# A change to a kernel

A Trainium2 kernel in raw Bass. Each change is traced through the code before it is run; then its result is given, and at the end why.

## The inputs

From the reference program:

~~~python
kernel_name = 'mk_macaron_d1_jaxref_r2_50e679'
~~~

The reference program's inputs, by name, type and shape:

~~~text
L0_attn_x: float32 [4, 4096, 512]
L0_attn_qkv_w: float32 [1536, 512]
L0_attn_qkv_b: float32 [1536]
L0_attn_rpb: float32 [16, 25]
L0_attn_proj_w: float32 [512, 512]
L0_attn_proj_b: float32 [512]
L0_ffn_weight: float32 [512, 512]
L0_ffn_bias: float32 [512]
~~~

## The kernel

This version passes the check below. Parts that the changes do not touch are left out, as marked.

~~~python
from contextlib import ExitStack
import concourse.bass as bass
from concourse import mybir
ALU = mybir.AluOpType
ACT = mybir.ActivationFunctionType
AX = mybir.AxisListType
F32 = mybir.dt.float32
F16 = mybir.dt.float16
BF16 = mybir.dt.bfloat16
F8 = mybir.dt.float8e4
I32 = mybir.dt.int32
RMAX = bass.bass_isa.ReduceOp.max
P = 128
C = 512
KC = C // P
BATCH, LENGTH = 4, 4096
TOKENS = BATCH * LENGTH
GROUP = 512
SUB = GROUP // P
GROUPS = TOKENS // GROUP
GROUPS_PER_BATCH = LENGTH // GROUP
BLOCK = 32
BLOCKS = SUB * C // BLOCK
FP6_MAX = 7.5
# ... lines 25 to 28 left out
CHUNK = 32
# ... lines 30 to 36 left out
LN_STEPS = 8
LN_UP = 2.0 ** 11
W_UP = 2.0 ** 14
P_UP = 2.0 ** 14
FP8_UP = 2.0 ** 6
TIE = 2.0 ** -27
PARTS = ((0, 0), (0, 1), (1, 0))
class Turn:
    def __init__(self, h, u, U=2):
        self.h, self.u, self.U = h, u, U
    def back(self, k):
        v = self.u - k
        return Turn(self.h + v // self.U, v % self.U, self.U)
# ... lines 50 to 52 left out
    def within(self, count):
        return not isinstance(self.h, int) or 0 <= self.n < count
def need(eng, sem, count):
    if not isinstance(count, int) or count > 0:
        eng.wait_ge(sem, count)
def take(eng, s):
    eng.sem_inc(s["passed"], 1)
def steps(eng, U, first, last, end, body):
    for h in range(first):
        for u in range(U):
            body(Turn(h, u, U))
    with eng.Fori(first, last) as h:
        for u in range(U):
            body(Turn(h, u, U))
    for n in range(U * last, end):
        body(Turn(n // U, n % U, U))
class Consts:
    pass
def setup(nc, ctx, wctx, k, ins, scratch):
    def keep(name, shape, dt, c=None):
        return (c or ctx).enter_context(nc.sbuf_tensor(name, shape, dt))
    k.ident = keep("ident", [P, P], F16)
# ... lines 75 to 80 stand in the diff
    k.qk_bias = keep("qk_bias", [P, 8], F32)
    k.sc = keep("sc", [P, 16], F32)
    k.tie = keep("tie", [P, 1], F32)
    k.minus_half = keep("minus_half", [P, SUB], F32)
    k.window_bias = keep("window_bias", [P, 3, KC, 2, WIN], F32)
    k.w_qkv = keep("w_qkv", [P, 2, KC, 3 * C], F16, wctx)
    k.D_FFN, k.S_KV, k.S_Q, k.D_S, k.D_PROJ = (k.sc[:, i:i + 1] for i in range(5))
    with ExitStack() as tmp:
        def sb(name, shape, dt):
            return tmp.enter_context(nc.sbuf_tensor(name, shape, dt))
        def sem(name):
            return tmp.enter_context(nc.semaphore(name))
# ... lines 93 to 96 left out
        brow = sb("brow", [1, C], F32)
        bhi = sb("bhi", [1, 3, C], BF16)
        am = sb("am", [P, BLOCKS], F32)
# ... lines 100 to 108 left out
        hi = sb("hi_w", [P, 5, KC, C], F16)
        lo = sb("lo_w", [P, 5, KC, C], F16)
# ... lines 111 to 114 left out
        s2 = sb("s2", [P, 8], F32)
# ... lines 116 to 119 left out
        t_hi = tmp.enter_context(nc.psum_tensor("t_hi_w", [P, 2, KC, C], F16))
        t_lo = tmp.enter_context(nc.psum_tensor("t_lo_w", [P, 2, KC, C], F16))
        in_ffn, in_qkv, in_proj = sem("in_ffn"), sem("in_qkv"), sem("in_proj")
        in_bias, in_rpb, in_rows = sem("in_bias"), sem("in_rpb"), sem("in_rows")
        padded, wb_spread = sem("padded"), sem("wb_spread")
        pool_step, dve_step, act_step = sem("pool_step"), sem("dve_step"), sem("act_step")
        rpb_zero, wb_masked, maxed = sem("rpb_zero"), sem("wb_masked"), sem("maxed")
        ident_done, zero_done = sem("ident_done"), sem("zero_done")
        div_done, near_done, ffn_done = sem("div_done"), sem("near_done"), sem("ffn_done")
        w_scaled, lo_ffn = sem("w_scaled"), sem("lo_ffn")
        local_max, scaled, hi_done, lo_done = sem("local_max"), sem("scaled"), sem("hi_done"), sem("lo_done")
        turned, out_hi, out_lo, rows_done = sem("turned_w"), sem("out_hi"), sem("out_lo"), sem("rows_done")
# ... lines 132 to 135 left out
        NM = len(matrices)
        with nc.Block() as block:
            @block.sync
            def _(sp):
                sp.dma_start(raw_ffn[:], ins["ffn_w"].rearrange("(o p) i -> p o i", p=P)).then_inc(in_ffn, 16)
                sp.dma_start(raw_qkv[:], ins["qkv_w"].rearrange("(o p) i -> p o i", p=P)).then_inc(in_qkv, 16)
                sp.dma_start(raw_proj[:], ins["proj_w"].rearrange("(o p) i -> p o i", p=P)).then_inc(in_proj, 16)
                with nc.allow_non_contiguous_dma("biases, once"):
                    sp.dma_start(qb[:], ins["qkv_b"].rearrange("(o p) -> p o", p=P)).then_inc(in_bias, 16)
                row = ins["qkv_b"].rearrange("(a n) -> a n", a=1)[:, 2 * C:3 * C]
# ... lines 146 to 152 stand in the diff
                        sp.dma_start(raw_rpb[q:q + 1, :, q:q + 2 * K - 1],
                                     ins["rpb"].rearrange("(a h) j -> a h j", a=1)).then_inc(in_rpb, 16)
                    sp.wait_ge(zero_done, 1)
                    for part in range(2):
                        for at in (0, NS + TOKENS):
                            sp.dma_start(scratch["k"][part, :, :, at:at + NS].rearrange("g p c -> p g c"),
                                         zeros[:, 0:KC * NS].rearrange("p (g c) -> p g c", g=KC)).then_inc(padded, 16)
                            sp.dma_start(scratch["v"][part, at:at + NS, :], zeros[0:NS, :]).then_inc(padded, 16)
                    sp.wait_ge(wb_masked, 1)
                    for h in range(HG):
# ... lines 163 to 166 left out
                for part in range(3):
                    sp.dma_start(k.bias_ffn[part:part + 1, :], bhi[:, part, :]).then_inc(in_rows, 16)
# ... lines 169 to 171 left out
            def _(pool):
                done = [0]
                def link(op):
                    done[0] += 1
                    op.then_inc(pool_step, 1)
                    pool.wait_ge(pool_step, done[0])
# ... lines 178 to 207 left out
            def _(dve):
                done = [0]
                def link(op):
                    done[0] += 1
                    op.then_inc(dve_step, 1)
                    dve.wait_ge(dve_step, done[0])
                bw = [P, BLOCKS, BLOCK]
# ... lines 215 to 246 left out
                for i, w in ((1, raw_qkv), (2, raw_proj)):
                    dve.tensor_reduce(out=mx[:, i:i + 1], in_=w[:].rearrange("p o i -> p (o i)"), axis=AX.X, op=ALU.max,
                                      apply_absolute_value=True)
                dve.tensor_reduce(out=mx[:, 3:4], in_=qb[:], axis=AX.X, op=ALU.max,
                                  apply_absolute_value=True).then_inc(local_max, 1)
# ... lines 252 to 258 left out
                ts = dve.tensor_scalar
                ts(s2[:, 0:4], inv[:], W_UP, None, ALU.mult).then_inc(scaled, 1)
# ... lines 261 to 267 left out
                dve.tensor_tensor(out=blocks(fw), in0=blocks(r_near[:]), in1=wsc[:].unsqueeze(2).to_broadcast(bw),
                                  op=ALU.mult).then_inc(ffn_done, 1)
                dve.wait_ge(hi_done, NM)
                dve.scalar_tensor_tensor(out=lo[:, NM - 1], in0=raw_ffn[:], scalar=s2[:, 0:1], in1=hi[:, NM - 1],
                                         op0=ALU.mult, op1=ALU.subtract).then_inc(lo_ffn, 1)
                dve.wait_ge(scaled, 1)
                ts(k.D_FFN, e2[:, 0:1], 0.5 / (W_UP * LN_UP), None, ALU.mult)
                link(ts(s2[:, 4:5], inv[:, 0:1], W_UP * LN_UP, None, ALU.mult))
                link(ts(s2[:, 5:6], s2[:, 3:4], float(HEAD_DIM) ** -0.5, None, ALU.mult))
                link(ts(s2[:, 7:8], e2[:, 3:4], 1.0 / W_UP, None, ALU.mult))
                link(dve.scalar_tensor_tensor(out=k.S_KV, in0=e2[:, 1:2], scalar=1.0 / (W_UP * LN_UP), in1=s2[:, 3:4],
                                              op0=ALU.mult, op1=ALU.mult))
                ts(k.S_Q, k.S_KV, float(HEAD_DIM) ** -0.5, None, ALU.mult)
                dve.tensor_tensor(out=k.D_S, in0=s2[:, 7:8], in1=s2[:, 7:8], op=ALU.mult)
                dve.scalar_tensor_tensor(out=k.D_PROJ, in0=e2[:, 2:3], scalar=1.0 / W_UP, in1=s2[:, 7:8],
                                         op0=ALU.mult, op1=ALU.mult)
# ... lines 284 to 290 stand in the diff
                        link(dve.tensor_tensor(out=brow[:], in0=brow[:], in1=bhi[:, part, :], op=ALU.subtract))
                dve.engine_nop().then_inc(rows_done, 1)
                dve.wait_ge(wb_spread, 3 * HG * 16)
                for e, variants in enumerate(((1, 0), (0, 0), (0, 2))):
                    for j, v in enumerate(variants):
                        dve.tensor_copy(k.window_bias[:, e, :, j, :], wb[:, v])
                for c, (w, i, dst) in enumerate(matrices):
                    dve.wait_ge(turned, 2 * c + 2)
                    dve.tensor_copy(dst[1], t_lo[:, c % 2]).then_inc(out_lo, 1)
            @block.scalar
            def _(act):
                act.wait_ge(div_done, 1)
                act.activation(q_near[:], y[:], ACT.Copy, scale=1.0 / FP8_UP, saturate=False).then_inc(near_done, 1)
                act.wait_ge(ident_done, 1)
                act.activation(q_low[:], y[:], ACT.Identity, bias=k.tie[:, 0:1], scale=1.0 / FP8_UP,
                               saturate=False).then_inc(near_done, 1)
                act.wait_ge(scaled, 1)
                for c, (w, i, dst) in enumerate(matrices):
                    if c < NM - 1:
                        act.activation(w, w, ACT.Copy, scale=s2[:, i:i + 1]).then_inc(w_scaled, 1)
                        act.wait_ge(w_scaled, c + 1)
                        act.copy(hi[:, c], w).then_inc(hi_done, 1)
                    else:
                        act.wait_ge(ffn_done, 1)
                        act.activation(hi[:, c], w, ACT.Copy, scale=s2[:, i:i + 1]).then_inc(hi_done, 1)
                for c, (w, i, dst) in enumerate(matrices):
                    act.wait_ge(turned, 2 * c + 1)
                    act.copy(dst[0], t_hi[:, c % 2]).then_inc(out_hi, 1)
            @block.tensor
            def _(pe):
                pe.wait_ge(ident_done, 1)
                for c in range(NM):
                    if c < NM - 1:
                        pe.wait_ge(lo_done, c + 1)
# ... lines 325 to 333 left out
def layer_norm_stats(pool, k, sems, t, mv, stat, up):
    ve, r, sq, rn, nb = (stat[:, i] for i in range(5))
    chain, count = sems["chain"], t.n * LN_STEPS
    def link(i, op):
        op.then_inc(chain, 1)
        pool.wait_ge(chain, count + i)
        take(pool, sems)
    tt, ts = pool.tensor_tensor, pool.tensor_scalar
    link(1, ts(ve, mv[:, :, 1], LN_EPS, None, ALU.add))
    link(2, tt(out=r, in0=ve, in1=k.minus_half[:], op=ALU.pow))
    link(3, tt(out=sq, in0=r, in1=r, op=ALU.mult))
    link(4, tt(out=sq, in0=sq, in1=ve, op=ALU.mult))
    link(5, ts(sq, sq, -0.5 * up, 1.5 * up, ALU.mult, ALU.add))
    link(6, tt(out=rn, in0=sq, in1=r, op=ALU.mult))
    link(7, tt(out=nb, in0=mv[:, :, 0], in1=rn, op=ALU.mult))
    link(8, ts(nb, nb, -1.0, None, ALU.mult))
def ffn_phase(nc, k, tag, src, dst):
    RING = 8
    src_v = src.rearrange("(t p s) c -> p t (s c)", p=P, s=SUB)
    dst_v = dst.rearrange("(t p s) c -> p t (s c)", p=P, s=SUB)
    W = SUB * C
    LAG_LN, LAG_Q, LAG_LO, LAG_T, LAG_MM, LAG_OUT = range(1, 7)
    with ExitStack() as ctx:
        def sb(name, shape, dt):
            return ctx.enter_context(nc.sbuf_tensor(tag + name, shape, dt))
        def sem(name):
            return ctx.enter_context(nc.semaphore(tag + name))
        xr = sb("x_ring", [P, RING * W], F32)
        xn = sb("xn", [P, 2, W], F32)
        q8 = sb("q8", [P, 2, W], F8)
        xd = sb("xd", [P, 2, W], F32)
        hi = sb("hi", [P, 2, W], F16)
        lo = sb("lo", [P, 2, W], F16)
        hi_t = sb("hi_t", [P, 2, KC, GROUP], F16)
        lo_t = sb("lo_t", [P, 2, KC, GROUP], F16)
        bst = sb("bst", [P, 2, SUB, 6], F32)
        mv = sb("mv", [P, 2, SUB, 2], F32)
        stat = sb("stat", [P, 2, 5, SUB], F32)
        am = sb("am", [P, 2, BLOCKS], F32)
        scale = sb("scale", [P, 2, BLOCKS], F32)
        scale_up = sb("scale_up", [P, 2, BLOCKS], F32)
        rscale = sb("rscale", [P, 2, BLOCKS], F32)
        t_hi = ctx.enter_context(nc.psum_tensor(tag + "t_hi", [P, KC, GROUP], F16))
        t_lo = ctx.enter_context(nc.psum_tensor(tag + "t_lo", [P, KC, GROUP], F16))
        acc = ctx.enter_context(nc.psum_tensor(tag + "acc", [P, SUB, C], F32))
        loaded = [sem(f"loaded{i}") for i in range(2)]
        stored = [sem(f"stored{i}") for i in range(2)]
# ... lines 381 to 386 left out
        blocks = lambda t: t.rearrange("p (b c) -> p b c", c=BLOCK)
        bw = [P, BLOCKS, BLOCK]
        def run(eng, body):
            steps(eng, 2, RING // 2 + 1, GROUPS // 2, GROUPS + LAG_OUT, body)
        with nc.Block() as block:
            @block.sync
            def _(sp):
                def body(t):
                    if t.within(GROUPS):
                        need(sp, s["averaged"], t.n - 1)
                        u = t.back(RING)
                        if u.within(GROUPS):
                            need(sp, stored[u.u], 16 * (u.h + 1))
                        sp.dma_start(xr[:, slot(t)], src_v[:, bass.ds(t.n, 1), :]).then_inc(loaded[t.u], 16)
                    u = t.back(LAG_OUT)
                    if u.within(GROUPS):
                        need(sp, s["summed"], SUB * (u.n + 1))
                        sp.dma_start(dst_v[:, bass.ds(u.n, 1), :], xr[:, slot(u)]).then_inc(stored[u.u], 16)
# ... lines 405 to 443 left out
                        dve.tensor_copy(lo_t[:, u.u], t_lo[:]).then_inc(s["lo_out"], 1)
# ... lines 445 to 454 left out
            def _(act):
                def body(t):
                    u = t.back(LAG_LN)
                    if u.within(GROUPS):
# ... lines 459 to 461 left out
                        for i in range(SUB):
                            op = act.activation(xn[:, u.u, i * C:(i + 1) * C], xr[:, sub_at(u, i)], ACT.Identity,
                                                bias=stat[:, u.u, 4, i:i + 1], scale=stat[:, u.u, 3, i:i + 1])
# ... lines 465 to 471 left out
                    if u.within(GROUPS):
                        need(act, s["divided"], u.n + 1)
                        take(act, s)
                        act.activation(q8[:, u.u], xn[:, u.u], ACT.Identity, bias=k.tie[:, 0:1], scale=1.0 / FP8_UP,
                                       saturate=False).then_inc(s["rounded"], 1)
# ... lines 477 to 481 left out
            def _(pool):
                def body(t):
                    u = t.back(LAG_Q)
                    if u.within(GROUPS):
                        need(pool, s["scales"], u.n + 1)
                        x = blocks(xn[:, u.u])
                        pool.tensor_tensor(out=x, in0=x, in1=rscale[:, u.u].unsqueeze(2).to_broadcast(bw),
                                           op=ALU.mult).then_inc(s["divided"], 1)
                    u = t.back(LAG_LO)
                    if u.within(GROUPS):
                        need(pool, s["hi_done"], u.n + 1)
                        need(pool, s["turned_lo"], u.n - 1)
                        pool.tensor_tensor(out=lo[:, u.u], in0=xd[:, u.u], in1=hi[:, u.u],
                                           op=ALU.subtract).then_inc(s["lo_done"], 1)
                    u = t
                    if u.within(GROUPS):
                        need(pool, s["averaged"], u.n + 1)
                        take(pool, s)
                        layer_norm_stats(pool, k, s, u, mv[:, u.u], stat[:, u.u], 1.0)
                run(pool, body)
            @block.tensor
            def _(pe):
                def body(t):
                    u = t.back(LAG_T)
                    if u.within(GROUPS):
                        for x, dst, ready, free, done in ((hi, t_hi, "hi_done", "hi_out", "turned_hi"),
# ... lines 508 to 514 left out
                            op.then_inc(s[done], 1)
                    u = t.back(LAG_MM)
                    if u.within(GROUPS):
                        need(pe, s["hi_out"], u.n + 1)
                        need(pe, s["lo_out"], u.n + 1)
                        for i in range(SUB):
                            need(pe, s["summed"], (u.n - 1) * SUB + i + 1)
                            for kc in range(KC):
                                for a, b in PARTS:
                                    pe.matmul(acc[:, i], (hi_t, lo_t)[a][:, u.u, kc, i * P:(i + 1) * P],
                                              k.w_ffn[:, b, kc, :], start=(kc == 0 and (a, b) == (0, 0)), stop=False)
# ... lines 526 to 714 stand in the diff
    dst_v = dst.rearrange("(n p) c -> p n c", p=P)
    UG = GROUP // P
    U = 2 * UG
    LAG_S, LAG_N, LAG_P, LAG_T, LAG_PV, LAG_C, LAG_OUT = range(1, 8)
    CHUNKS = P // CHUNK
    ROWS = PAIRS * KC * 2
    HALF = ROWS // PAIRS
    with ExitStack() as ctx:
        def sb(name, shape, dt):
            return ctx.enter_context(nc.sbuf_tensor("att_" + name, shape, dt))
        def ps(name, shape, dt):
            return ctx.enter_context(nc.psum_tensor("att_" + name, shape, dt))
        def sem(name):
            return ctx.enter_context(nc.semaphore("att_" + name))
# ... lines 729 to 739 left out
        ctx_f = sb("ctx", [P, 2, KC, P], F32)
        ctx_t = [sb(f"ctx_t_{part}", [P, 2, KC, P], F16) for part in ("hi", "lo")]
# ... lines 742 to 745 left out
        q_loaded = [sem(f"q_loaded{i}") for i in range(2)]
        k_loaded = [sem(f"k_loaded{i}") for i in range(2)]
        v_loaded = [sem(f"v_loaded{i}") for i in range(2)]
        x_loaded = [sem(f"x_loaded{i}") for i in range(2)]
        stored = [sem(f"stored{i}") for i in range(2)]
# ... lines 751 to 758 left out
        with nc.Block() as block:
            @block.sync
            def _(sp):
# ... lines 762 to 773 left out
                def body(t):
                    queries_and_keys(t)
                    u = t.back(1)
                    if u.within(GROUPS):
                        need(sp, s["weighted"], (u.n - 1) * UG)
                        sp.wait_ge(s["v_zero"], 2)
                        for part, at in ((0, 0), (0, WIN), (1, 0)):
                            rows = scratch["v"][part, bass.ds(u.n * GROUP, GROUP + 2 * NS), :]
                            windows = bass.AP(rows.tensor, rows.offset, [[C, WIN], [CHUNK * C, GROUP // CHUNK], [1, C]])
                            sp.dma_start(vals[at:at + WIN, u.u, :, part, :], windows).then_inc(v_loaded[u.u], 16)
                    u = t.back(3)
                    if u.within(GROUPS):
                        need(sp, s["summed"], (u.n + 1) * UG)
                        sp.dma_start(dst_v[:, bass.ds(u.n * UG, UG), :], x[:, u.u]).then_inc(stored[u.u], 16)
                    u = t.back(1)
                    if u.within(GROUPS):
                        need(sp, stored[u.u], 16 * u.h)
                        sp.dma_start(x[:, u.u], src_v[:, bass.ds(u.n * UG, UG), :]).then_inc(x_loaded[u.u], 16)
# ... lines 792 to 932 left out
            def _(pe):
# ... lines 934 to 950 left out
                def transposes(u, pair):
                    if pair == 0:
                        need(pe, s["p_lo"], u.n + 1)
                        need(pe, s["out_second"], u.n)
                    else:
                        need(pe, s["out_first"], u.n + 1)
                    for r in range(HALF):
                        op = pe.transpose(t_ps[:, r], prob[:, u.u % 2, pair * HALF + r], k.ident[:])
                    op.then_inc(s["turned"], 1)
# ... lines 960 to 982 left out
                def body(t):
                    w, v, o = t.back(LAG_T), t.back(LAG_PV), t.back(LAG_OUT)
                    if w.within(UNITS):
                        transposes(w, 0)
                    if o.within(UNITS):
                        project(o)
                    if w.within(UNITS):
                        transposes(w, 1)
                    if t.within(UNITS):
                        scores(t)
                    if v.within(UNITS):
                        weigh(v)
                run(pe, body)
def program(nc, x, qkv_w, qkv_b, rpb, proj_w, proj_b, ffn_w, ffn_b, out):
    x = x.rearrange("b l c -> (b l) c")
    out = out.rearrange("b l c -> (b l) c")
    x1 = nc.dram_tensor("x_after_ffn", [TOKENS, C], F32).ap()
    x2 = nc.dram_tensor("x_after_attention", [TOKENS, C], F32).ap()
    scratch = {
        "q": nc.dram_tensor("q_parts", [2, P, KC * TOKENS], F16).ap(),
        "k": nc.dram_tensor("k_parts", [2, KC, P, TOKENS + 2 * NS], F16).ap(),
        "v": nc.dram_tensor("v_parts", [2, TOKENS + 2 * NS, C], F16).ap(),
    }
    ins = dict(qkv_w=qkv_w, qkv_b=qkv_b, rpb=rpb, proj_w=proj_w, proj_b=proj_b, ffn_w=ffn_w, ffn_b=ffn_b)
    k = Consts()
# ... lines 1008 to 1017 stand in the diff
def kernel(**inputs):
    import numpy as np
    import concourse.bacc as bacc
    from concourse.bass_utils import run_bass_kernel_spmd
    nc = bacc.Bacc("TRN2", target_bir_lowering=False, num_devices=1)
    arrays, args = {}, []
    for name in _INS:
        a = np.ascontiguousarray(inputs[name])
        arrays[f"in_{name}"] = a
        args.append(nc.dram_tensor(f"in_{name}", a.shape, mybir.dt.from_np(a.dtype), kind="ExternalInput").ap())
    shape, dtype = _OUT
# ... lines 1029 to 1031 left out
~~~

## The check

Each version is built for the chip and then run in the instruction-level simulator with its race detector on. The run must end, and the outputs must be finite and agree with the reference within bounds. A version can fail by a data race, a semaphore race, a deadlock, NaN or inf, wrong values, a read of memory that it has not written, or a refusal by the build. The simulator fills memory that was never written with NaN and refuses most reads of bytes that still belong to an earlier tile.

## Change 1, to the kernel above

~~~diff
--- before.py
+++ after.py
@@ -75,6 +75,7 @@
     k.w_ffn = keep("w_ffn", [P, 2, KC, C], F16)
     k.w_proj = keep("w_proj", [P, 2, KC, C], F16)
     k.bias_ffn = keep("bias_ffn", [3, C], BF16)
+    k.half_bias = keep("half_bias", [P, C], F32)
     k.bias_proj = keep("bias_proj", [P, C], F32)
     k.ones = keep("ones", [3, P], BF16)
     k.v_bias = keep("v_bias", [P, C], F32)
@@ -146,7 +147,8 @@
                 sp.dma_start(k.v_bias[:], row.to_broadcast([P, C])).then_inc(in_bias, 16)
                 row = ins["proj_b"].rearrange("(a n) -> a n", a=1)
                 sp.dma_start(k.bias_proj[:], row.to_broadcast([P, C])).then_inc(in_bias, 16)
-                sp.dma_start(brow[:], ins["ffn_b"].rearrange("(a n) -> a n", a=1)).then_inc(in_bias, 16)
+                row = ins["ffn_b"].rearrange("(a n) -> a n", a=1)
+                sp.dma_start(k.half_bias[:], row.to_broadcast([P, C])).then_inc(in_bias, 16)
                 sp.wait_ge(rpb_zero, 1)
                 with nc.allow_non_contiguous_dma("relative position bias, once"):
                     for q in range(CHUNK):
@@ -284,7 +286,8 @@
                 ts(k.qk_bias[:, 0:KC], qb[:, 0:KC], s2[:, 5:6], None, ALU.mult)
                 ts(k.qk_bias[:, KC:2 * KC], qb[:, KC:2 * KC], s2[:, 3:4], None, ALU.mult)
                 ts(k.v_bias[:], k.v_bias[:], s2[:, 3:4], None, ALU.mult)
-                link(ts(brow[:], brow[:], s2[0:1, 4:5], None, ALU.mult))
+                link(ts(brow[:], k.half_bias[0:1, :], s2[0:1, 4:5], None, ALU.mult))
+                link(ts(k.half_bias[:], k.half_bias[:], 0.5, None, ALU.mult))
                 for part in range(3):
                     link(dve.tensor_copy(bhi[:, part, :], brow[:]))
                     if part < 2:
@@ -526,189 +529,308 @@
                             pe.matmul(acc[:, i], k.ones[:], k.bias_ffn[:], start=False,
                                       stop=True).then_inc(s["multiplied"], 1)
                 run(pe, body)
-def qkv_phase(nc, k, src, scratch):
-    src_v = src.rearrange("(n p) c -> p n c", p=P)
+def ffn_qkv_phase(nc, k, src, dst, scratch):
+    U = 4
     NB = 3 * KC
     RING = 4
     ACT_BLOCKS = 2 * KC
+    MID = NB - 2
     W = SUB * C
-    LEAD, TAIL = 3, 3
+    src_v = src.rearrange("(t s p) c -> p t s c", p=P, s=SUB)
+    dst_v = dst.rearrange("(t s p) c -> p t s c", p=P, s=SUB)
     with ExitStack() as ctx:
         def sb(name, shape, dt):
-            return ctx.enter_context(nc.sbuf_tensor("qkv_" + name, shape, dt))
+            return ctx.enter_context(nc.sbuf_tensor("fq_" + name, shape, dt))
         def sem(name):
-            return ctx.enter_context(nc.semaphore("qkv_" + name))
-        x = sb("x", [P, 2, SUB, C], F32)
-        xn = sb("xn", [P, 2, W], F32)
-        hi = sb("hi", [P, 2, W], F16)
-        lo = sb("lo", [P, 2, W], F16)
-        hi_t = sb("hi_t", [P, 2, KC, GROUP], F16)
-        lo_t = sb("lo_t", [P, 2, KC, GROUP], F16)
-        bst = sb("bst", [P, 2, SUB, 6], F32)
-        mv = sb("mv", [P, 2, SUB, 2], F32)
-        stat = sb("stat", [P, 2, 5, SUB], F32)
+            return ctx.enter_context(nc.semaphore("fq_" + name))
+        x = sb("x", [P, U, SUB, C], F32)
+        xn = sb("xn", [P, W], F32)
+        q8 = sb("q8", [P, W], F8)
+        xd = sb("xd", [P, W], F32)
+        yn = sb("yn", [P, W], F32)
+        hi, lo, hi_t, lo_t = (sb(n, [P, W], F16) for n in ("f_hi", "f_lo", "f_hi_t", "f_lo_t"))
+        y_hi, y_lo, y_hi_t, y_lo_t = (sb(n, [P, W], F16) for n in ("y_hi", "y_lo", "y_hi_t", "y_lo_t"))
+        bst, bst_y = (sb(n, [P, 2, SUB, 6], F32) for n in ("bst", "bst_y"))
+        mv, mv_y = (sb(n, [P, 2, SUB, 2], F32) for n in ("mv", "mv_y"))
+        stat, stat_y = (sb(n, [P, 2, 5, SUB], F32) for n in ("stat", "stat_y"))
+        am, scale, scale_up, rscale = (sb(n, [P, 2, BLOCKS], F32) for n in ("am", "scale", "scale_up", "rscale"))
         val = sb("val", [P, RING, C], F32)
-        out = [sb(f"out_{part}", [P, 2, NB, C], F16) for part in ("hi", "lo")]
-        t_hi = ctx.enter_context(nc.psum_tensor("qkv_t_hi", [P, KC, GROUP], F16))
-        t_lo = ctx.enter_context(nc.psum_tensor("qkv_t_lo", [P, KC, GROUP], F16))
-        acc = ctx.enter_context(nc.psum_tensor("qkv_acc", [P, RING, C], F32))
-        loaded = [sem(f"loaded{i}") for i in range(2)]
-        stored = [sem(f"stored{i}") for i in range(2)]
-        names = ("chain", "passed", "stats", "averaged", "ln_done", "hi_done", "lo_done", "turned_hi",
-                 "turned_lo", "hi_out", "lo_out", "multiplied", "qk_val", "v_val", "out_hi", "out_lo")
+        out = [sb(f"out_{part}", [P, NB, C], F16) for part in ("hi", "lo")]
+        t_hi = ctx.enter_context(nc.psum_tensor("fq_t_hi", [P, KC, GROUP], F16))
+        t_lo = ctx.enter_context(nc.psum_tensor("fq_t_lo", [P, KC, GROUP], F16))
+        acc = ctx.enter_context(nc.psum_tensor("fq_acc", [P, RING, C], F32))
+        loaded = [sem(f"loaded{i}") for i in range(U)]
+        stored = [sem(f"stored{i}") for i in range(U)]
+        out_stored = [sem(f"{n}_stored") for n in "qkv"]
+        names = ("chain", "passed", "stats", "averaged", "ln_done", "absmaxed", "floored", "scales", "divided", "rounded",
+                 "dequantised", "hi_done", "lo_done", "turned_hi", "turned_lo", "hi_out", "lo_out", "x_biased", "ffn_done",
+                 "summed", "y_chain", "y_stats", "y_averaged", "y_ln_done", "y_hi_done", "y_lo_done", "y_turned_hi",
+                 "y_turned_lo", "y_hi_out", "y_lo_out", "multiplied", "qk_val", "v_val", "out_hi", "out_lo")
         s = {n: sem(n) for n in names}
-        STORES = 6 * 16
+        ln_y = {"chain": s["y_chain"], "passed": s["passed"]}
+        blocks = lambda t: t.rearrange("p (b c) -> p b c", c=BLOCK)
+        flat = lambda t: t.rearrange("p s c -> p (s c)")
+        channels_first = lambda t: t[:].rearrange("p (g n) -> p g n", g=KC)
+        bw = [P, BLOCKS, BLOCK]
         def run(eng, body):
-            steps(eng, 2, LEAD, GROUPS // 2, GROUPS + TAIL, body)
-        def val_done(eng, u, b):
-            if b < ACT_BLOCKS:
-                need(eng, s["qk_val"], u.n * ACT_BLOCKS + b + 1)
-            else:
-                need(eng, s["v_val"], u.n * SUB + b - ACT_BLOCKS + 1)
+            steps(eng, U, 1, GROUPS // U, GROUPS + 3, body)
+        def place_free(eng, u, b):
+            if b % KC == 0:
+                need(eng, out_stored[b // KC], 2 * 16 * u.n)
         with nc.Block() as block:
             @block.sync
             def _(sp):
                 def body(t):
                     if t.within(GROUPS):
-                        need(sp, s["ln_done"], t.n - 1)
-                        sp.dma_start(x[:, t.u], src_v[:, bass.ds(t.n * SUB, SUB), :]).then_inc(loaded[t.u], 16)
+                        need(sp, stored[t.u], 16 * t.h)
+                        take(sp, s)
+                        need(sp, s["y_ln_done"], t.n - U + 1)
+                        sp.dma_start(x[:, t.u], src_v[:, bass.ds(t.n, 1)].rearrange("p t s c -> p (t s) c")).then_inc(
+                            loaded[t.u], 16)
+                    u = t.back(2)
+                    if u.within(GROUPS):
+                        need(sp, s["summed"], SUB * (u.n + 1))
+                        sp.dma_start(dst_v[:, bass.ds(u.n, 1)].rearrange("p t s c -> p (t s) c"), x[:, u.u]).then_inc(
+                            stored[u.u], 16)
                     u = t.back(3)
                     if u.within(GROUPS):
                         need(sp, s["out_lo"], NB * u.n + KC)
                         for part in range(2):
                             sp.dma_start(scratch["q"][part, :, bass.ds(u.n * KC * GROUP, KC * GROUP)],
-                                         out[part][:, u.u, 0:KC, :].rearrange("p g c -> p (g c)")).then_inc(stored[u.u], 16)
+                                         out[part][:, 0:KC, :].rearrange("p g c -> p (g c)")).then_inc(out_stored[0], 16)
                         need(sp, s["out_lo"], NB * u.n + 2 * KC)
                         for part in range(2):
                             sp.dma_start(scratch["k"][part, :, :, bass.ds(u.n * GROUP + NS, GROUP)].rearrange("g p c -> p g c"),
-                                         out[part][:, u.u, KC:2 * KC, :]).then_inc(stored[u.u], 16)
+                                         out[part][:, KC:2 * KC, :]).then_inc(out_stored[1], 16)
                         need(sp, s["out_lo"], NB * (u.n + 1))
                         for part in range(2):
                             sp.dma_start(scratch["v"][part, bass.ds(u.n * GROUP + NS, GROUP), :].rearrange("(s p) c -> p s c", p=P),
-                                         out[part][:, u.u, 2 * KC:NB, :]).then_inc(stored[u.u], 16)
+                                         out[part][:, 2 * KC:NB, :]).then_inc(out_stored[2], 16)
                 run(sp, body)
-                for i in range(2):
-                    sp.wait_ge(stored[i], STORES * GROUPS // 2)
+                for i in range(U):
+                    sp.wait_ge(stored[i], 16 * GROUPS // U)
+                for i in range(3):
+                    sp.wait_ge(out_stored[i], 2 * 16 * GROUPS)
             @block.vector
             def _(dve):
-                def statistics(u):
-                    dve.wait_ge(loaded[u.u], 16 * (u.h + 1))
+                def statistics(u, part, mean, done, whole):
                     for i in range(SUB):
-                        op = dve.bn_stats(out=bst[:, u.u, i], in_=x[:, u.u, i])
-                    op.then_inc(s["stats"], 1)
-                    need(dve, s["stats"], u.n + 1)
+                        op = dve.bn_stats(out=part[:, u.u % 2, i], in_=x[:, u.u, i])
+                    op.then_inc(s[done], 1)
+                    need(dve, s[done], u.n + 1)
                     take(dve, s)
                     for i in range(SUB):
-                        op = dve.bn_aggr(out=mv[:, u.u, i], in_=bst[:, u.u, i])
-                    op.then_inc(s["averaged"], 1)
-                def body(t):
-                    u = t.back(2)
-                    if u.within(GROUPS):
-                        need(dve, s["turned_lo"], u.n + 1)
-                        need(dve, s["multiplied"], (u.n - 1) * NB)
-                        dve.tensor_copy(lo_t[:, u.u], t_lo[:]).then_inc(s["lo_out"], 1)
-                    u = t.back(3)
-                    if not u.within(GROUPS):
-                        if t.within(GROUPS):
-                            statistics(t)
-                        return
-                    need(dve, stored[u.u], STORES * u.h)
-                    for b in range(NB):
-                        if b == KC and t.within(GROUPS):
-                            statistics(t)
-                        if b >= ACT_BLOCKS:
-                            need(dve, s["multiplied"], u.n * NB + b + 1)
-                            need(dve, s["out_lo"], u.n * NB + b - RING + 1)
-                            need(dve, s["out_hi"], u.n * NB + b - RING + 1)
-                            dve.scalar_tensor_tensor(out=val[:, b % RING], in0=acc[:, b % RING], scalar=k.S_KV, in1=k.v_bias[:],
-                                                     op0=ALU.mult, op1=ALU.add).then_inc(s["v_val"], 1)
-                        need(dve, s["out_hi"], u.n * NB + b + 1)
-                        dve.tensor_tensor(out=out[1][:, u.u, b], in0=val[:, b % RING], in1=out[0][:, u.u, b],
-                                          op=ALU.subtract).then_inc(s["out_lo"], 1)
+                        op = dve.bn_aggr(out=mean[:, u.u % 2, i], in_=part[:, u.u % 2, i])
+                    op.then_inc(s[whole], 1)
+                def lo_of_block(u, b):
+                    place_free(dve, u, b)
+                    if b >= ACT_BLOCKS:
+                        need(dve, s["multiplied"], u.n * NB + b + 1)
+                        need(dve, s["out_lo"], u.n * NB + b - RING + 1)
+                        need(dve, s["out_hi"], u.n * NB + b - RING + 1)
+                        dve.scalar_tensor_tensor(out=val[:, b % RING], in0=acc[:, b % RING], scalar=k.S_KV, in1=k.v_bias[:],
+                                                 op0=ALU.mult, op1=ALU.add).then_inc(s["v_val"], 1)
+                    need(dve, s["out_hi"], u.n * NB + b + 1)
+                    dve.tensor_tensor(out=out[1][:, b], in0=val[:, b % RING], in1=out[0][:, b],
+                                      op=ALU.subtract).then_inc(s["out_lo"], 1)
+                def body(t):
+                    f, g = t.back(1), t.back(2)
+                    if g.within(GROUPS):
+                        need(dve, s["y_turned_lo"], g.n + 1)
+                        need(dve, s["multiplied"], g.n * NB)
+                        dve.tensor_copy(channels_first(y_lo_t), t_lo[:]).then_inc(s["y_lo_out"], 1)
+                    if t.within(GROUPS):
+                        dve.wait_ge(loaded[t.u], 16 * (t.h + 1))
+                        statistics(t, bst, mv, "stats", "averaged")
+                    if f.within(GROUPS):
+                        need(dve, s["x_biased"], f.n + 1)
+                        for i in range(SUB):
+                            need(dve, s["ffn_done"], f.n * SUB + i + 1)
+                            dve.scalar_tensor_tensor(out=x[:, f.u, i], in0=acc[:, i], scalar=k.D_FFN, in1=x[:, f.u, i],
+                                                     op0=ALU.mult, op1=ALU.add).then_inc(s["summed"], 1)
+                    if t.within(GROUPS):
+                        p = t.u % 2
+                        need(dve, s["ln_done"], t.n + 1)
+                        dve.tensor_reduce(out=am[:, p], in_=blocks(xn[:]), axis=AX.X, op=ALU.max,
+                                          apply_absolute_value=True).then_inc(s["absmaxed"], 1)
+                        need(dve, s["absmaxed"], t.n + 1)
+                        dve.tensor_scalar(scale[:, p], am[:, p], 1.0 / FP6_MAX, 1e-30, ALU.mult,
+                                          ALU.max).then_inc(s["floored"], 1)
+                        need(dve, s["floored"], t.n + 1)
+                        dve.tensor_scalar(scale_up[:, p], scale[:, p], LN_UP * FP8_UP, None, ALU.mult)
+                        dve.reciprocal(rscale[:, p], scale[:, p]).then_inc(s["scales"], 1)
+                    if f.within(GROUPS):
+                        need(dve, s["summed"], SUB * (f.n + 1))
+                        statistics(f, bst_y, mv_y, "y_stats", "y_averaged")
+                    if t.within(GROUPS):
+                        need(dve, s["rounded"], t.n + 1)
+                        need(dve, s["lo_done"], t.n)
+                        take(dve, s)
+                        dve.tensor_tensor(out=blocks(xd[:]), in0=blocks(q8[:]),
+                                          in1=scale_up[:, t.u % 2].unsqueeze(2).to_broadcast(bw),
+                                          op=ALU.mult).then_inc(s["dequantised"], 1)
+                    if g.within(GROUPS):
+                        for b in range(MID):
+                            lo_of_block(g, b)
+                    if t.within(GROUPS):
+                        need(dve, s["turned_lo"], t.n + 1)
+                        need(dve, s["ffn_done"], t.n * SUB)
+                        dve.tensor_copy(channels_first(lo_t), t_lo[:]).then_inc(s["lo_out"], 1)
+                    if g.within(GROUPS):
+                        for b in range(MID, NB):
+                            lo_of_block(g, b)
                 run(dve, body)
             @block.scalar
             def _(act):
-                def normalise(u):
-                    need(act, s["chain"], LN_STEPS * (u.n + 1))
-                    need(act, s["lo_done"], u.n - 1)
+                def hi_of_block(u, b):
+                    place_free(act, u, b)
+                    if b < ACT_BLOCKS:
+                        need(act, s["multiplied"], u.n * NB + b + 1)
+                        need(act, s["out_lo"], u.n * NB + b - RING + 1)
+                        act.activation(val[:, b % RING], acc[:, b % RING], ACT.Identity, bias=k.qk_bias[:, b:b + 1],
+                                       scale=(k.S_Q if b < KC else k.S_KV)).then_inc(s["qk_val"], 1)
+                        need(act, s["qk_val"], u.n * ACT_BLOCKS + b + 1)
+                    else:
+                        need(act, s["v_val"], u.n * SUB + b - ACT_BLOCKS + 1)
+                    act.copy(out[0][:, b], val[:, b % RING]).then_inc(s["out_hi"], 1)
+                def normalise(u, to, st, done):
                     for i in range(SUB):
-                        op = act.activation(xn[:, u.u, i * C:(i + 1) * C], x[:, u.u, i], ACT.Identity,
-                                            bias=stat[:, u.u, 4, i:i + 1], scale=stat[:, u.u, 3, i:i + 1])
-                    op.then_inc(s["ln_done"], 1)
-                    need(act, s["ln_done"], u.n + 1)
-                    need(act, s["turned_hi"], u.n - 1)
-                    act.copy(hi[:, u.u], xn[:, u.u]).then_inc(s["hi_done"], 1)
-                def body(t):
-                    u = t.back(2)
-                    if u.within(GROUPS):
-                        need(act, s["turned_hi"], u.n + 1)
-                        need(act, s["multiplied"], (u.n - 1) * NB)
-                        act.copy(hi_t[:, u.u], t_hi[:]).then_inc(s["hi_out"], 1)
-                    u = t.back(3)
-                    if not u.within(GROUPS):
-                        if t.back(1).within(GROUPS):
-                            normalise(t.back(1))
-                        return
-                    need(act, stored[u.u], STORES * u.h)
-                    for b in range(NB):
-                        if b == 1 and t.back(1).within(GROUPS):
-                            normalise(t.back(1))
-                        if b < ACT_BLOCKS:
-                            need(act, s["multiplied"], u.n * NB + b + 1)
-                            need(act, s["out_lo"], u.n * NB + b - RING + 1)
-                            act.activation(val[:, b % RING], acc[:, b % RING], ACT.Identity, bias=k.qk_bias[:, b:b + 1],
-                                           scale=(k.S_Q if b < KC else k.S_KV)).then_inc(s["qk_val"], 1)
-                        val_done(act, u, b)
-                        act.copy(out[0][:, u.u, b], val[:, b % RING]).then_inc(s["out_hi"], 1)
+                        op = act.activation(to[:, i * C:(i + 1) * C], x[:, u.u, i], ACT.Identity,
+                                            bias=st[:, u.u % 2, 4, i:i + 1], scale=st[:, u.u % 2, 3, i:i + 1])
+                    op.then_inc(s[done], 1)
+                def body(t):
+                    f, g = t.back(1), t.back(2)
+                    if g.within(GROUPS):
+                        need(act, s["y_turned_hi"], g.n + 1)
+                        need(act, s["multiplied"], g.n * NB)
+                        act.copy(channels_first(y_hi_t), t_hi[:]).then_inc(s["y_hi_out"], 1)
+                    if t.within(GROUPS):
+                        need(act, s["chain"], LN_STEPS * (t.n + 1))
+                        need(act, s["rounded"], t.n)
+                        normalise(t, xn, stat, "ln_done")
+                    if g.within(GROUPS):
+                        for b in range(2):
+                            hi_of_block(g, b)
+                    if t.within(GROUPS):
+                        need(act, s["divided"], t.n + 1)
+                        need(act, s["dequantised"], t.n)
+                        take(act, s)
+                        act.activation(q8[:], xn[:], ACT.Identity, bias=k.tie[:, 0:1], scale=1.0 / FP8_UP,
+                                       saturate=False).then_inc(s["rounded"], 1)
+                    if g.within(GROUPS):
+                        for b in range(2, 4):
+                            hi_of_block(g, b)
+                    if t.within(GROUPS):
+                        need(act, s["dequantised"], t.n + 1)
+                        need(act, s["turned_hi"], t.n)
+                        act.copy(hi[:], xd[:]).then_inc(s["hi_done"], 1)
+                    if f.within(GROUPS):
+                        need(act, s["y_chain"], LN_STEPS * (f.n + 1))
+                        need(act, s["y_lo_done"], f.n)
+                        normalise(f, yn, stat_y, "y_ln_done")
+                        need(act, s["y_ln_done"], f.n + 1)
+                        need(act, s["y_turned_hi"], f.n)
+                        act.copy(y_hi[:], yn[:]).then_inc(s["y_hi_done"], 1)
+                    if g.within(GROUPS):
+                        for b in range(4, MID):
+                            hi_of_block(g, b)
+                    if t.within(GROUPS):
+                        need(act, s["turned_hi"], t.n + 1)
+                        need(act, s["ffn_done"], t.n * SUB)
+                        act.copy(channels_first(hi_t), t_hi[:]).then_inc(s["hi_out"], 1)
+                    if g.within(GROUPS):
+                        for b in range(MID, NB):
+                            hi_of_block(g, b)
                 run(act, body)
             @block.gpsimd
             def _(pool):
                 def body(t):
-                    u = t.back(1)
-                    if u.within(GROUPS):
-                        need(pool, s["hi_done"], u.n + 1)
-                        need(pool, s["turned_lo"], u.n - 1)
-                        pool.tensor_tensor(out=lo[:, u.u], in0=xn[:, u.u], in1=hi[:, u.u],
-                                           op=ALU.subtract).then_inc(s["lo_done"], 1)
+                    f = t.back(1)
                     if t.within(GROUPS):
                         need(pool, s["averaged"], t.n + 1)
                         take(pool, s)
-                        layer_norm_stats(pool, k, s, t, mv[:, t.u], stat[:, t.u], LN_UP)
+                        layer_norm_stats(pool, k, s, t, mv[:, t.u % 2], stat[:, t.u % 2], 1.0)
+                        need(pool, s["ln_done"], t.n + 1)
+                        pool.tensor_tensor(out=x[:, t.u], in0=x[:, t.u], in1=k.half_bias[:].unsqueeze(1).to_broadcast([P, SUB, C]),
+                                           op=ALU.add).then_inc(s["x_biased"], 1)
+                        need(pool, s["scales"], t.n + 1)
+                        pool.tensor_tensor(out=blocks(xn[:]), in0=blocks(xn[:]),
+                                           in1=rscale[:, t.u % 2].unsqueeze(2).to_broadcast(bw),
+                                           op=ALU.mult).then_inc(s["divided"], 1)
+                    if f.within(GROUPS):
+                        need(pool, s["y_averaged"], f.n + 1)
+                        take(pool, s)
+                        layer_norm_stats(pool, k, ln_y, f, mv_y[:, f.u % 2], stat_y[:, f.u % 2], LN_UP)
+                    if t.within(GROUPS):
+                        need(pool, s["hi_done"], t.n + 1)
+                        need(pool, s["turned_lo"], t.n)
+                        pool.tensor_tensor(out=lo[:], in0=xd[:], in1=hi[:], op=ALU.subtract).then_inc(s["lo_done"], 1)
+                    if f.within(GROUPS):
+                        need(pool, s["y_hi_done"], f.n + 1)
+                        need(pool, s["y_turned_lo"], f.n)
+                        pool.tensor_tensor(out=y_lo[:], in0=yn[:], in1=y_hi[:], op=ALU.subtract).then_inc(s["y_lo_done"], 1)
                 run(pool, body)
             @block.tensor
             def _(pe):
-                def body(t):
-                    u = t.back(2)
-                    if u.within(GROUPS):
-                        for x_, dst, ready, free, done in ((hi, t_hi, "hi_done", "hi_out", "turned_hi"),
-                                                           (lo, t_lo, "lo_done", "lo_out", "turned_lo")):
-                            need(pe, s[ready], u.n + 1)
-                            need(pe, s[free], u.n)
+                def transposes(parts):
+                    for part, bank, ready, free, done in parts:
+                        need(pe, *ready)
+                        need(pe, *free)
+                        for kc in range(KC):
+                            for i in range(SUB):
+                                op = pe.transpose(bank[:, kc, i * P:(i + 1) * P], part[:, i * C + kc * P:i * C + (kc + 1) * P],
+                                                  k.ident[:])
+                        op.then_inc(s[done], 1)
+                def qkv(u, b):
+                    n = u.back(-1)
+                    if b >= RING:
+                        need(pe, s["qk_val"], u.n * ACT_BLOCKS + b - RING + 1)
+                    elif n.within(GROUPS):
+                        need(pe, s["summed"], n.n * SUB + b + 1)
+                    else:
+                        need(pe, s["v_val"], (u.n - 1) * SUB + b + 1)
+                    for kc in range(KC):
+                        for a, c in PARTS:
+                            if b < ACT_BLOCKS:
+                                w = k.w_qkv[:, a, kc, b * P:(b + 1) * P]
+                                m = (y_hi_t, y_lo_t)[c][:, kc * GROUP:(kc + 1) * GROUP]
+                            else:
+                                at = kc * GROUP + (b - ACT_BLOCKS) * P
+                                w = (y_hi_t, y_lo_t)[a][:, at:at + P]
+                                m = k.w_qkv[:, c, kc, 2 * C:3 * C]
+                            op = pe.matmul(acc[:, b % RING], w, m, start=(kc == 0 and (a, c) == (0, 0)),
+                                           stop=(kc == KC - 1 and (a, c) == PARTS[-1]))
+                    op.then_inc(s["multiplied"], 1)
+                def body(t):
+                    f, g = t.back(1), t.back(2)
+                    if g.within(GROUPS):
+                        n = g.n + 2 if f.within(GROUPS) else GROUPS
+                        transposes(((y_hi, t_hi, (s["y_hi_done"], g.n + 1), (s["hi_out"], n), "y_turned_hi"),
+                                    (y_lo, t_lo, (s["y_lo_done"], g.n + 1), (s["lo_out"], n), "y_turned_lo")))
+                    if f.within(GROUPS):
+                        need(pe, s["hi_out"], f.n + 1)
+                        need(pe, s["lo_out"], f.n + 1)
+                        for i in range(SUB):
+                            need(pe, s["v_val"], (f.n - 2) * SUB + i + 1)
+                            need(pe, s["summed"], (f.n - 1) * SUB + i + 1)
                             for kc in range(KC):
-                                for i in range(SUB):
-                                    op = pe.transpose(dst[:, kc, i * P:(i + 1) * P],
-                                                      x_[:, u.u, i * C + kc * P:i * C + (kc + 1) * P], k.ident[:])
-                            op.then_inc(s[done], 1)
-                    u = t.back(3)
-                    if u.within(GROUPS):
-                        need(pe, s["hi_out"], u.n + 1)
-                        need(pe, s["lo_out"], u.n + 1)
-                        x_t = (hi_t, lo_t)
-                        for b in range(NB):
-                            if b < RING:
-                                need(pe, s["v_val"], (u.n - 1) * SUB + b + 1)
-                            else:
-                                need(pe, s["qk_val"], u.n * ACT_BLOCKS + b - RING + 1)
-                            for kc in range(KC):
-                                for a, c in PARTS:
-                                    if b < ACT_BLOCKS:
-                                        w, m = k.w_qkv[:, a, kc, b * P:(b + 1) * P], x_t[c][:, u.u, kc, :]
-                                    else:
-                                        i = b - ACT_BLOCKS
-                                        w, m = x_t[a][:, u.u, kc, i * P:(i + 1) * P], k.w_qkv[:, c, kc, 2 * C:3 * C]
-                                    op = pe.matmul(acc[:, b % RING], w, m, start=(kc == 0 and (a, c) == (0, 0)),
-                                                   stop=(kc == KC - 1 and (a, c) == PARTS[-1]))
-                            op.then_inc(s["multiplied"], 1)
+                                for a, b in PARTS:
+                                    at = kc * GROUP + i * P
+                                    op = pe.matmul(acc[:, i], (hi_t, lo_t)[a][:, at:at + P], k.w_ffn[:, b, kc, :],
+                                                   start=(kc == 0 and (a, b) == (0, 0)),
+                                                   stop=(kc == KC - 1 and (a, b) == PARTS[-1]))
+                            op.then_inc(s["ffn_done"], 1)
+                    if g.within(GROUPS):
+                        need(pe, s["y_hi_out"], g.n + 1)
+                        need(pe, s["y_lo_out"], g.n + 1)
+                        for b in range(MID):
+                            qkv(g, b)
+                    if t.within(GROUPS):
+                        transposes(((hi, t_hi, (s["hi_done"], t.n + 1), (s["y_hi_out"], t.n - 1), "turned_hi"),
+                                    (lo, t_lo, (s["lo_done"], t.n + 1), (s["y_lo_out"], t.n - 1), "turned_lo")))
+                    if g.within(GROUPS):
+                        for b in range(MID, NB):
+                            qkv(g, b)
                 run(pe, body)
 def attention_phase(nc, k, src, dst, scratch):
     src_v = src.rearrange("(n p) c -> p n c", p=P)
@@ -1008,10 +1130,9 @@
     with ExitStack() as ctx:
         with ExitStack() as wctx:
             setup(nc, ctx, wctx, k, ins, scratch)
-            ffn_phase(nc, k, "ffn1_", x, x1)
-            qkv_phase(nc, k, x1, scratch)
+            ffn_qkv_phase(nc, k, x, x1, scratch)
         attention_phase(nc, k, x1, x2, scratch)
-        ffn_phase(nc, k, "ffn2_", x2, out)
+        ffn_phase(nc, k, "ffn_", x2, out)
 _INS = ["L0_attn_x", "L0_attn_qkv_w", "L0_attn_qkv_b", "L0_attn_rpb", "L0_attn_proj_w", "L0_attn_proj_b",
         "L0_ffn_weight", "L0_ffn_bias"]
 _OUT = ((BATCH, LENGTH, C), "float32")
~~~

### Trace

1. The diff in order.
 - `setup`: new `k.half_bias` [P, 512] F32, 2048 bytes per partition.
 - SP in `setup`: the `ffn_b` DMA now fills `k.half_bias` on all partitions. It still adds 16 to `in_bias`.
 - DVE in `setup`: `brow` comes from `k.half_bias[0:1, :]`, then `k.half_bias` is halved.
 - `qkv_phase` becomes `ffn_qkv_phase`: U=4, four x slots, single-buffered xn/q8/xd/yn and f16 tiles, single `out`, shared `t_hi`/`t_lo`/`acc`, new semaphores.
 - `program`: the first `ffn_phase` and `qkv_phase` are replaced by the fused phase. The last `ffn_phase` has a new tag.

2. `half_bias`. Who writes it first? The DMA does, with the same 16 on `in_bias`, so that total is unchanged. The wait itself is in lines left out. `link(ts(brow...))` waits for its own completion before the in-place halving, so the read of row 0 precedes the write. `s2[:, 4:5]` was linked earlier. The pool reads `half_bias` only in a later Block. Closed.

3. Space. x 32768, xn+xd+yn 24576, q8 2048, eight f16 tiles 32768, val 8192, out 24576 and small tiles 2880 give 127808 bytes. Printed constants add about 49 KiB plus `window_bias`, so the sum is not near 208 KiB. PSUM: `t_hi` 4096 bytes (2 banks), `t_lo` 2, `acc` 4, eight in all. Semaphores: 4+4+3+35=46.

4. Loop bounds. `steps(eng, 4, 1, 8, 35, body)` gives turns 0..3, a loop over h=1..7 (turns 4..31), then 32..34. Inside the loop `back(3)` is at least 1, so the unconditional `within` is true. `u.back(-1)` of g is at most 30 there. At turn 33 g=31 and n=32, so the `else` branch is taken. At turn 34 only SP works, storing group 31. Final waits are 16*8=128 on `stored` and 1024 on `out_stored`, and both match the increments.

5. x slot. Load of t=4 into slot 0 waits `stored[0]`>=16 and `y_ln_done`>=1, so group 0 has been stored and read by ACT. The DVE `bn_stats` of y precedes `y_chain`, hence `y_ln_done`. Pool's `x + half_bias` waits `ln_done`, so ACT has read plain x, and it had waited `averaged`, so DVE statistics are finished. DVE's sum waits `x_biased`>=f+1. `statistics(f)` waits `summed`>=4(f+1). Ordered.

6. Single-buffered tiles.
 - xn(t) is rewritten after `rounded`>=t, which follows `divided`, `scales` and the absmax read.
 - q8(t) waits `dequantised`>=t.
 - xd(t) waits `lo_done`>=t, and pool took `hi_done` before that, so ACT's read of xd is covered.
 - hi(t) waits `dequantised`>=t+1, which implies `lo_done`>=t for pool's read of hi, plus `turned_hi`>=t.
 - lo(t) waits `turned_lo`>=t.
 - yn waits `y_lo_done`>=f, y_hi adds `y_turned_hi`>=f, and y_lo waits `y_turned_lo`>=f.
 - DVE reads `scale_up` that DVE wrote. The wait on `rounded` comes through `divided` from `scales`, which the reciprocal after it increments. The Trainium skill warns that a same-engine read after write needs a semaphore, and this chain supplies one.

7. Two-slot statistics, parity `u % 2`. stat(t) overwrites t-2, but pool waited `ln_done`>=t in the previous turn. stat_y(f): pool waited `y_hi_done`>=f, which is beyond ACT's use of f-2. mv_y(f) on DVE: it waited `y_turned_lo`>=f at the turn's top, so pool is past f-2. The two chains use separate semaphores, each counted from n*8.

8. Shared transpose banks. Could the FFN transpose overwrite y data not yet copied? PE at turn 5 does y(3) after `hi_out`>=5 (FFN 0..4 copied), then FFN(5) after `y_hi_out`>=4 (y 0..3 copied). At turn 1 there is no y, but the FFN matmul of group 0 waits `hi_out`>=1 and `lo_out`>=1 before T(1). At turn 33 n=GROUPS=32, which is reachable. The copies into `hi_t` wait `ffn_done`>=4t, and those into `y_hi_t` wait `multiplied`>=12g. No overlap remains.

9. `acc` banks. The skill's PSUM page makes two engines on one bank and quadrant an error, so each handover matters.
 - FFN f into bank i: the last user is block 8+i of group f-2, and the wait is `v_val`>=(f-2)*4+i+1.
 - qkv(g, b<4) waits `summed`>=4(g+1)+b+1, the FFN drain of that bank; for g=31 it is `v_val`>=120+b+1.
 - qkv(g, 11) reuses the bank of block 7: `qk_val`>=8g+8.
 - Every accumulation starts with `start` on its own full bank and finishes before the bank's next group starts.

10. `val` and `out`. ACT writing val for b=0 waits `out_lo`>=12g-3, block 8 of the previous group. V blocks wait both `out_lo` and `out_hi` of b-4. `out` blocks 0, 4 and 8 wait `out_stored[b//4]`>=32g. The stores of group g cannot be issued until both writers have passed that wait, so a later DMA cannot fill in for an unfinished one. Ordered.

11. Deadlock question, turn t with f=t-1, g=t-2. SP's turn needs only summed(t-2) from turn t-1, out_lo(t-3) from turn t-1 and y_ln(t-4), so `place_free` is met. PE: yT(g) uses last turn's outputs; ffn(f) too. DVE: y_lo copy, stats(t), sum(f), absmax after ACT's normalise(t). ACT blocks 0,1 need the sum only. Pool divides after `scales`, then ACT rounds. DVE y stats precede dequantisation and need only the sum. ACT blocks 2,3 need `out_lo` of the previous group at most. Pool: LNy(f), then lo(t) after ACT hi(t), then ACT y_hi(f), then pool y_lo(f). Blocks 4..9 interleave with the ring of four. PE T(t) needs hi(t) and lo(t), both ahead of ACT block 4 or independent of it. DVE copies lo_t before blocks 10,11, whose `v_val` ACT awaits after its own hi_t copy. No cycle.

12. Values. `D_FFN` holds the factor 0.5, and x + 0.5*b + D_FFN*acc equals the old sum with the bias in the matmul. LN in the FFN uses 1.0 and `scale_up` carries LN_UP, as in `ffn_phase`; the y norm uses LN_UP as the old qkv did. Token order `(t s p)` is the same for load, store, transposes and v rows. With t of length 1, `(t s)` strides merge exactly.

13. Operands. Pool touches only SBUF, PSUM is read by DVE and ACT, and DMA stays off PSUM. The broadcast `[P, SUB, C]` matches x[:, t.u].

14. Forecast: no fault found. The riskiest access is PE writing `t_hi`/`t_lo` for alternating owners, closed by `(s["hi_out"], n)` and `(s["y_hi_out"], t.n - 1)`. What remains open is builder limits and lines left out, including the attention phase's space with 2 KiB more.

Verdict before the run: it passes the check (chance of passing: 84 in 100).

### Result

The version passed the check.

## Why change 1 passed

A near version failed with a data race:

~~~text
RaceCondition: Single-core race (core 0)
READ(fq_y_hi_t) without proper synchronization with prior op WRITE(fq_y_hi_t) which is Activation instruction #36, but this READ is only synchronized with Activation instructions through #35.
Prior Instruction I-1794 : ACT TensorCopy wait:S[fq_y_turned_hi]>=1 out=[dt.float16@fq_y_hi_t_set:[[2048, 128], [1, 2048]]] in=[dt.float16@fq_t_hi_set:[[2048, 128], [1, 2048]]]  update:S[fq_y_hi_out]++1
[cut]
~~~

From that version to this one:

~~~diff
--- before.py
+++ after.py
@@ -584,4 +584,5 @@
                     if t.within(GROUPS):
                         need(sp, stored[t.u], 16 * t.h)
+                        take(sp, s)
                         need(sp, s["y_ln_done"], t.n - U + 1)
                         sp.dma_start(x[:, t.u], src_v[:, bass.ds(t.n, 1)].rearrange("p t s c -> p (t s) c")).then_inc(
@@ -821,4 +822,6 @@
                             op.then_inc(s["ffn_done"], 1)
                     if g.within(GROUPS):
+                        need(pe, s["y_hi_out"], g.n + 1)
+                        need(pe, s["y_lo_out"], g.n + 1)
                         for b in range(MID):
                             qkv(g, b)
~~~

In the fused phase PE reads `y_hi_t` and `y_lo_t`, which ACT and DVE fill by copying `t_hi` and `t_lo` in the same turn. The tiles have one buffer each, and the read of group g must follow that group's copy. `need(pe, s["y_hi_out"], g.n + 1)` and `need(pe, s["y_lo_out"], g.n + 1)`, placed before `qkv(g, b)`, order this. This rule comes from the code and the message.

The near version lacked both waits. Its message names a READ of `fq_y_hi_t` against the ACT TensorCopy #36, which waits `fq_y_turned_hi` >= 1 and so is the copy for group 0. The reader is synchronised only through ACT #35, likely the group 1 copy into `hi_t`, which PE already awaits through `hi_out` >= 2. The reader is likely a `qkv(0, b)` matmul with b below `RING`. Those blocks wait only for `summed`, a DVE count that says nothing of ACT's copy. Blocks from `RING` on wait for `qk_val`, which ACT raises after the copy.

The `y_lo_out` wait guards the DVE copy. The message does not show that side failing; DVE issues the copy before the sums, so `summed` may already cover it for groups 0 to 30 (not run). For group 31 the blocks below `RING` wait for `v_val` counts that DVE raises in the turn before, which do not cover its copy. The other differing line, `take(sp, s)`, raises `passed`, on which no printed line waits, and the message does not name it.

On a chip. No chip run of this version is shown, and a pass in the simulator leaves that open.

The trace in hindsight. The forecast was right, but the trace never checked the wait that the near version lacked. Step 8 covers only who may overwrite `hi_t`, `y_hi_t` and the banks, and step 14 names the banks as the riskiest access; PE's read after the copy was left unexamined.

Step 11 has three false phrases. "ACT blocks 0,1 need the sum only": they also wait `multiplied` >= 12g+b+1, `out_lo` >= 12g+b-3 and, for block 0, `out_stored[0]` >= 32g. Blocks 2,3 "need `out_lo` of the previous group at most": they wait `multiplied` too. SP "needs only" three counts: it also waits `stored[t.u]`. The conclusion of no cycle stands. Step 3's "about 49 KiB" is also off: the printed constants without `window_bias` come to 48756 bytes per partition, about 47.6 KiB, which does not change its conclusion.

Step 2's DMA wait, step 12's "as in `ffn_phase`" for `scale_up` and the space total rested on left-out lines. The pass settles the build's space question and the simulated order.

To carry over. When a fused phase lets one engine read a tile that another engine copies in the same turn, check that the reader waits on that copy's own semaphore or on a count that covers the copy, since a count from a third engine need not cover it.
